# A change to a kernel

A Trainium2 kernel in raw Bass. Each change is traced through the code before it is run; then its result is given, and at the end why.

## The inputs

From the reference program:

~~~python
kernel_name = 'mk_conv_seq_d2_conv_nchw256_r2_a0c261'
~~~

The reference program's inputs, by name, type and shape:

~~~text
x: float32 [8, 128, 64, 64]
L0_conv_sa_wq: float32 [128, 128]
L0_conv_sa_wk: float32 [128, 128]
L0_conv_sa_wv: float32 [128, 128]
L0_conv_sa_wf: float32 [128, 128]
L0_conv_sa_bf: float32 [128]
L0_conv_ca_wq: float32 [128, 128]
L0_conv_ca_wk: float32 [128, 128]
L0_conv_ca_wv: float32 [128, 128]
L0_conv_ca_wf: float32 [128, 128]
L0_conv_ca_bf: float32 [128]
L0_conv_ln_self_g: float32 [128]
L0_conv_ln_self_b: float32 [128]
L0_conv_ln_cross_g: float32 [128]
L0_conv_ln_cross_b: float32 [128]
L0_conv_ffn_w1: float32 [128, 512]
L0_conv_ffn_b1: float32 [512]
L0_conv_ffn_w2: float32 [512, 128]
L0_conv_ffn_b2: float32 [128]
L0_conv_ln_out_g: float32 [128]
L0_conv_ln_out_b: float32 [128]
L1_conv_weight: float32 [128, 128, 3, 3]
L1_conv_gamma: float32 [128]
L1_conv_beta: float32 [128]
~~~

## The kernel

This version passes the check below. Parts that the changes do not touch are left out, as marked.

~~~python
from contextlib import ExitStack
from collections import namedtuple
import concourse.bass as bass
from concourse import mybir
ALU = mybir.AluOpType
ACT = mybir.ActivationFunctionType
AX = mybir.AxisListType
F32 = mybir.dt.float32
F16 = mybir.dt.float16
BF16 = mybir.dt.bfloat16
IMAGES, C, H, W = 8, 128, 64, 64
WIN = 8
TOK = WIN * WIN
HEADS = 8
DH = C // HEADS
STRIPS = H // WIN
SW = WIN * W
PAIRS = SW // (2 * TOK)
DOWN = 4
LH = H // DOWN
LT = LH * LH
LPAIRS = LT // (2 * TOK)
STRIDE = WIN // DOWN
KP = LH - STRIDE + WIN
DF = 512
FB = DF // C
VC = 96
MAP = W + 2
TAPS = 9
EPS = 1e-5
QS = DH ** -0.5
CHUNK = 1024
CHUNKS = H * W // CHUNK
PER = STRIPS // 2
Unit = namedtuple("Unit", "kind half par no pairs body crosses image i")
def attention_conv(nc, x, wq, wk, wv, wf, bias_rows, gains, shifts, b1, w1, w2, convw, bn, consts, out):
    with ExitStack() as ctx:
        def sb(name, shape, dt=F32):
            return ctx.enter_context(nc.sbuf_tensor(name, shape, dt))
        def bank(name):
            return ctx.enter_context(nc.psum_tensor(name, [128, 512], F32))
        def sem(name):
            return ctx.enter_context(nc.semaphore(name))
        self_out = nc.dram_tensor("self_out", (IMAGES * STRIPS, C, SW), F32, kind="Internal").ap()
        ffn_out = nc.dram_tensor("ffn_out", (IMAGES, C, H * W), F32, kind="Internal").ap()
# ... lines 46 to 54 left out
        headmask = sb("headmask", [128, 4])
# ... lines 56 to 64 left out
        xself = sb("xself", [128, 2, SW])
# ... lines 66 to 68 left out
        qc_hi = sb("qc_hi", [128, 8 * TOK], F16)
        qc_lo = sb("qc_lo", [128, 8 * TOK], F16)
        qm_hi = sb("qm_hi", [128, 2, 8, 4, TOK], F16)
        qm_lo = sb("qm_lo", [128, 2, 8, 4, TOK], F16)
# ... lines 73 to 94 left out
        smap = sb("smap", [128, MAP, MAP], BF16)
        yconv = sb("yconv", [128, IMAGES * H * W], F16)
        ystats = sb("ystats", [128, IMAGES * STRIPS, 6])
# ... lines 98 to 100 left out
        ps_proj, ps_hid, ps_max, ps_o, ps_t, ps_y = (
            bank(n) for n in ("ps_proj", "ps_hid", "ps_max", "ps_o", "ps_t", "ps_y"))
# ... lines 103 to 105 left out
        s_xself_in = [sem("s_xself_in0"), sem("s_xself_in1")]
# ... lines 107 to 116 left out
        s_rstd2 = sem("s_rstd2")
        s_q = sem("s_q")
        s_k = sem("s_k")
        s_v = sem("s_v")
        s_proj_free = sem("s_proj_free")
        s_qhi = sem("s_qhi")
        s_qm = sem("s_qm")
        s_khi = sem("s_khi")
        s_ot = sem("s_ot")
        s_oT = sem("s_oT")
        s_y = sem("s_y")
        s_stats = sem("s_stats")
        s_mv = sem("s_mv")
# ... lines 130 to 144 left out
        s_relu = sem("s_relu")
# ... lines 146 to 152 left out
        s_sign = sem("s_sign")
# ... lines 154 to 159 left out
        s_conv = sem("s_conv")
        s_yconv = sem("s_yconv")
        s_ystats = sem("s_ystats")
# ... lines 163 to 166 left out
        s_sum = sem("s_sum")
        def pair_at(units, n):
            for u in units:
                if u is None or n < u.pairs:
                    return None if u is None else (u, n)
                n -= u.pairs
        def head(do, u):
            do("gather", u)
            for stage in ("queries", "keys", "values"):
                do(stage, u)
            do("rough", u, 0)
            do("scores", u, 0)
            do("rough", u, 1)
        ends_mixed = {
            "cross": ({0: ((), ("turn",), ("project",)), 1: (("apply",), (), ("spread",)),
                       2: ((), ("hidden0",), ("hidden1",)), 3: ((), ("hidden2",), ("hidden3",))},
                      {0: ((), ("hidden4",), ()), 1: (("apply2",), (), ("out",))}),
            "self": ({2: ((), ("turn",), ("project",)), 3: (("apply",), (), ("spread",))},
                     {0: ((), (), ("pool",))})}
        ends_narrow = {
            "cross": ({0: ((), ("turn",), ("project",)), 1: (("apply",), (), ("spread",)), 2: ((), ("hidden0",), ()),
                       3: ((), ("hidden1", "hidden2"), ("hidden3", "hidden4"))},
                      {0: (("apply2",), ("out",), ())}),
            "self": ({0: ((), ("turn",), ("project",)), 1: (("apply",), (), ("spread",)), 2: ((), ("pool",), ())},
                     {})}
        def run_unit(do, u, older, before, after, narrow):
            starts = {1: ("queries", "keys"), 2: ("values",)} if narrow else {
                0: ("queries",), 1: ("keys",), 2: ("values",)}
            tables = ends_narrow if narrow else ends_mixed
            def ends(k, place):
                for unit_of, distance in ((older, 1), (before, 0)):
                    if unit_of is not None:
                        for stage in tables[unit_of.kind][distance].get(k, ((), (), ()))[place]:
                            do(stage, unit_of)
            for k in range(u.pairs):
                nxt = pair_at((u, after), k + 1)
                over = pair_at((u, after), k + 2)
                if nxt:
                    do("scores", *nxt)
                if over:
                    do("rough", *over)
                ends(k, 0)
                if after and k == 0:
                    do("gather", after)
                if after:
                    for stage in starts.get(k, ()):
                        do(stage, after)
                ends(k, 1)
                do("weigh", u, k)
                ends(k, 2)
        def unit(kind, half, par, no, body, crosses, image, i):
            return Unit(kind, half, par, no, LPAIRS if kind == "low" else PAIRS, body, crosses, image, i)
        def strips_of_image(do, fori, units_at):
            def body(i):
                units = units_at(i)
                earlier = units_at(i - 1)[-2:] if not (type(i) is int and i == 0) else [None, None]
                later = units_at(i + 1)[0] if not (type(i) is int and i == PER - 1) else None
                row = earlier + units + [later]
                for n in range(2, len(row) - 1):
                    run_unit(do, row[n], row[n - 2], row[n - 1], row[n + 1], len(units) == 2)
            head(do, units_at(0)[0])
            body(0)
            with fori(0, PER - 2) as i:
                body(i + 1)
            body(PER - 1)
            return units_at(PER - 1)[-2:]
        def finish(do, older, last, low, image):
            strips = list(range(STRIPS)) if image is not None else []
            def some_conv(count):
                for _ in range(min(count, len(strips))):
                    do("conv", image, strips.pop(0))
            if older.kind == "cross":
                if last.kind == "self":
                    do("hidden4", older)
                do("apply2", older)
                do("out", older)
            do("turn", last)
            do("project", last)
            if last.kind == "cross":
                do("apply", last)
                do("spread", last)
                for b in range(FB + 1):
                    do(f"hidden{b}", last)
                do("apply2", last)
                do("out", last)
                some_conv(STRIPS)
                return
            some_conv(1)
            do("apply", last)
            do("spread", last)
            do("pool", last)
            some_conv(1)
            do("make_low", low)
            do("queries", low)
            some_conv(1)
            do("keys", low)
            do("values", low)
            do("rough", low, 0)
            some_conv(1)
            do("scores", low, 0)
            do("rough", low, 1)
            do("scores", low, 1)
            do("weigh", low, 0)
            do("weigh", low, 1)
            some_conv(1)
            do("turn", low)
            do("project", low)
            some_conv(1)
            do("apply", low)
            do("spread", low)
            some_conv(STRIPS)
            do("pad_low", low)
        def walk(fori, do):
            per_image = 2 * STRIPS + 1
            older, last = strips_of_image(do, fori, lambda i: [
                unit("self", h, h, i * 2 + h, i, 0, 0, i) for h in range(2)])
            finish(do, older, last, unit("low", 0, 0, STRIPS, 0, 0, 0, 0), None)
            with fori(0, IMAGES - 1) as n:
                def pairs_of_units(i):
                    no = n * per_image + (i * 4 + (STRIPS + 1))
                    bc = n * PER + i
                    return [unit("cross" if u % 2 == 0 else "self", u // 2, u % 2, no + u,
                                 bc if u % 2 == 0 else bc + PER, bc * 2 + (u + 1) // 2, n, i) for u in range(4)]
                older, last = strips_of_image(do, fori, pairs_of_units)
                finish(do, older, last,
                       unit("low", 0, 0, n * per_image + (3 * STRIPS + 1), n + 1, n * STRIPS + STRIPS, n, 0), n)
            older, last = strips_of_image(do, fori, lambda i: [
                unit("cross", h, h, i * 2 + (h + STRIPS + 1 + (IMAGES - 1) * per_image), i + (IMAGES - 1) * PER,
                     (i + (IMAGES - 1) * PER) * 2 + h, IMAGES - 1, i) for h in range(2)])
            finish(do, older, last, None, IMAGES - 1)
        def telling(stages):
            return lambda stage, *what: stages[stage](*what) if stage in stages else None
        def loads_after(u):
            if u.kind == "low" or (type(u.no) is int and u.no < 2):
                return None
            narrow = type(u.image) is int
            return u.no - 1 if narrow else u.no - 3
        def step(u):
            return PAIRS // u.pairs
        def pair_no(u, k):
            return u.no * PAIRS + k * step(u)
        def query_source(u):
            return xlow[:, :] if u.kind == "low" else (xself if u.kind == "self" else xcross)[:, u.half, :]
        def key_source(u):
            return xpatch[:, u.half, :] if u.kind == "cross" else query_source(u)
        def which(u):
            return 1 if u.kind == "cross" else 0
# ... lines 314 to 326 left out
        def _(sp):
            for to, src in setup_loads:
                sp.dma_start(to, src).then_inc(s_setup, 16)
            sp.wait_ge(s_prep_v, 2)
            for r in range(PAIRS):
                for part, src in ((0, brow_hi), (1, brow_lo)):
                    sp.dma_start(brow[part:part + 1, :, r, :],
                                 src[:, :].rearrange("p (a c) -> p a c", a=3)).then_inc(s_brow, 16)
            def load_tokens(u):
                strip = bass.ds(u.body * 2 + u.half, 1)
                if loads_after(u) is not None:
                    sp.wait_ge(s_y, loads_after(u))
                if u.kind == "self":
                    sp.dma_start(xself[:, u.half, :], x[strip, :, :].rearrange("a c t -> (a c) t")
                                 ).then_inc(s_xself_in[u.half], 16)
                if u.kind == "cross":
                    sp.wait_ge(s_self_stored[u.half], u.body * 16 + 16)
                    sp.dma_start(xcross[:, u.half, :], self_out[strip, :, :].rearrange("a c t -> (a c) t")
                                 ).then_inc(s_xcross[u.half], 16)
            walk(nc.sync.Fori, telling({"queries": load_tokens}))
            for h in range(2):
                sp.wait_ge(s_x2_stored[h], 16 * IMAGES * PER)
            def chunk(dram, image, q):
                return dram[bass.ds(image, 1), :, q * CHUNK:(q + 1) * CHUNK].rearrange("a c t -> (a c) t")
            def load(image, q):
                sp.wait_ge(s_last_out[q], image * 16)
                sp.dma_start(lastx[:, q, :], chunk(ffn_out, image, q)).then_inc(s_last_in[q], 16)
            def store(image, q):
                sp.wait_ge(s_sum, image * CHUNKS + q + 1)
                sp.dma_start(chunk(out, image, q), lastx[:, q, :]).then_inc(s_last_out[q], 16)
# ... lines 357 to 366 left out
            for q in range(CHUNKS):
                sp.wait_ge(s_last_out[q], 16 * IMAGES)
        @block.tensor
        def _(pe):
            mm = nc.tensor.matmul
            def project(u, kind):
                w = (wq_sb if kind == "q" else wk_sb)[:, which(u), :]
                src = (query_source(u) if kind == "q" else key_source(u)).rearrange(
                    "c (p w t) -> c p w t", w=2, t=TOK)
                n = u.pairs * TOK
                for g in range(2):
                    for win in range(2):
                        last = mm(ps_proj[64 * win:64 * win + 64, g * n:(g + 1) * n], w[:, 64 * g:64 * g + 64],
                                  src[:, :, win, :], start=True, stop=True, skip_group_check=True)
                last.then_inc(s_q if kind == "q" else s_k, 1)
            def project_q(u):
                if u.kind == "self":
                    pe.wait_ge(s_xself_in[u.half], u.body * 16 + 16)
                elif u.kind == "cross":
                    pe.wait_ge(s_xcross[u.half], u.body * 16 + 16)
                else:
                    pe.wait_ge(s_xlow, u.body + 1)
                pe.wait_ge(s_proj_free, u.no * 3)
                project(u, "q")
            def project_k(u):
                if u.kind == "cross":
                    pe.wait_ge(s_xpatch, u.body * 2 + (u.half + 1))
                pe.wait_ge(s_proj_free, u.no * 3 + 1)
                project(u, "k")
            def project_v(u):
                pe.wait_ge(s_proj_free, u.no * 3 + 2)
                src = key_source(u)
                for p in range(u.pairs):
                    last = mm(ps_proj[:, C * p:C * p + C], src[:, C * p:C * p + C], wv_sb[:, which(u), :],
                              start=True, stop=True, skip_group_check=True)
                last.then_inc(s_v, 1)
            def rough_scores(u, k):
                if k == 0:
                    pe.wait_ge(s_qm, u.no + 1)
                    pe.wait_ge(s_khi, u.no + 1)
                for j in range(4):
                    a = (j // 2) * u.pairs + k
                    last = mm(ps_max[:, 128 * j:128 * j + 128],
                              qm_hi[:, u.par, a, 2 * (j % 2):2 * (j % 2) + 2, :].rearrange("p h t -> p (h t)"),
                              ks_hi[:, u.par, a, :, :].rearrange("p w t -> p (w t)"),
                              start=True, stop=True, skip_group_check=True)
                last.then_inc(s_max, step(u))
            def scores(u, k):
                ps = ps_s[k % 2]
                if k == 0:
                    pe.wait_ge(s_proj_free, u.no * 3 + 2)
                for g in range(2):
                    a = g * u.pairs + k
                    for n, (kk, qq) in enumerate(((ks_hi, qm_hi), (ks_hi, qm_lo), (ks_lo, qm_hi))):
                        mm(ps[:, 256 * g:256 * g + 256], kk[:, u.par, a, :, :].rearrange("p w t -> p (w t)"),
                           qq[:, u.par, a, :, :].rearrange("p h t -> p (h t)"),
                           start=(g == 0 and n == 0), stop=False, skip_group_check=True)
                pe.wait_ge(s_negb, pair_no(u, k) + step(u))
                for j in range(4):
                    last = mm(ps[:, 128 * j:128 * j + 128],
                              negmax_b[:, k % 2, 2 * j:2 * j + 2, :].rearrange("p w t -> p (w t)"),
                              identb[:, :], start=False, stop=True, skip_group_check=True)
                last.then_inc(s_s, step(u))
            def weigh(u, k):
                if k == 0:
                    pe.wait_ge(s_proj_free, u.no * 3 + 3)
                pe.wait_ge(s_prob, pair_no(u, k) + step(u))
                pe.wait_ge(s_on, pair_no(u, k))
                for j in range(4):
                    last = mm(ps_o[:, VC * j:VC * j + VC], prob[:, k % 2, 128 * j:128 * j + 128],
                              vb[:, u.par, 4 * k + j, :], start=True, stop=True, skip_group_check=True)
                last.then_inc(s_pv, step(u))
            def turn_heads(u):
                pe.wait_ge(s_on, u.no * PAIRS + PAIRS)
                pe.wait_ge(s_xt_out, u.no)
                pe.wait_ge(s_sign, u.crosses)
                for p in range(u.pairs):
                    last = mm(ps_t[:, C * p:C * p + C], onorm[:, u.par, p, :], ident[:, :], is_transpose=True,
                              start=True, stop=True, skip_group_check=True)
                last.then_inc(s_ot, 1)
                residual(u, query_source(u), which(u))
            def residual(u, src, bias):
                for p in range(u.pairs):
                    mm(ps_y[:, C * p:C * p + C], src[:, C * p:C * p + C], ident[:, :], is_transpose=True,
                       start=(p == 0), stop=False, skip_group_check=True)
                mm(ps_y[:, 0:C * u.pairs], ones2[:, :],
                   brow[:, bias, 0:u.pairs, :].rearrange("p a c -> p (a c)"), start=False, stop=False,
                   skip_group_check=True)
            def project_out(u):
                pe.wait_ge(s_oT, u.no + 1)
                for p in range(u.pairs):
                    last = mm(ps_y[:, C * p:C * p + C], oT[:, C * p:C * p + C], wf_sb[:, which(u), :],
                              start=False, stop=True, skip_group_check=True)
                last.then_inc(s_y, 1)
            def turn_tokens(pairs, done):
                for p in range(pairs):
                    last = mm(ps_t[:, C * p:C * p + C], xn[:, C * p:C * p + C], ident[:, :], is_transpose=True,
                              start=True, stop=True, skip_group_check=True)
                last.then_inc(done, 1)
            def spread(u):
                pe.wait_ge(s_xn, u.no + 1)
                turn_tokens(u.pairs, s_xt)
            def hidden(u, b):
                if b == 0:
                    pe.wait_ge(s_xt_out, u.no + 1)
                    pe.wait_ge(s_yconv, u.image * STRIPS)
                pe.wait_ge(s_relu, u.crosses * FB + b)
                if b < FB:
                    mm(ps_hid[:, :], w1_sb[:, C * b:C * b + C], xf[:, :], start=True, stop=True,
                       skip_group_check=True).then_inc(s_hid, 1)
                if b == 0:
                    residual(u, xf, 2)
                else:
                    for p in range(PAIRS):
                        last = mm(ps_y[:, C * p:C * p + C], hid[:, b - 1, C * p:C * p + C], w2_sb[:, b - 1, :],
                                  start=False, stop=(b == FB), skip_group_check=True)
                if b == FB:
                    last.then_inc(s_y2, 1)
            def turn_out(u):
                pe.wait_ge(s_xn2, u.crosses + 1)
                turn_tokens(PAIRS, s_xt2)
            def conv(image, s):
                if s == 0:
                    pe.wait_ge(s_sign, image * STRIPS + STRIPS)
                    pe.wait_ge(s_relu, image * STRIPS * FB + STRIPS * FB)
                else:
                    pe.wait_ge(s_yconv, image * STRIPS + s)
                for t in range(TAPS):
                    dy, dx = t // 3, t % 3
                    last = mm(ps_hid[:, :].rearrange("p (r w) -> p r w", r=WIN), convs[:, t, :],
                              smap[:, WIN * s + dy:WIN * s + dy + WIN, dx:dx + W],
                              start=(t == 0), stop=(t == TAPS - 1), skip_group_check=True)
                last.then_inc(s_conv, 1)
            pe.wait_ge(s_setup, 16 * len(setup_loads))
            pe.wait_ge(s_brow, 16 * 2 * PAIRS)
            pe.wait_ge(s_prep_v, 3)
            pe.wait_ge(s_prep_a, 1)
# ... lines 504 to 510 left out
                "out": turn_out, "conv": conv}))
        @block.scalar
        def _(act):
            activation = nc.scalar.activation
            def take_q(u):
                act.wait_ge(s_q, u.no + 1)
                n = 2 * u.pairs * TOK
                activation(qc_hi[:, 0:n], ps_proj[:, 0:n], ACT.Identity, scale=QS).then_inc(s_qhi, 1)
            def take_k(u):
                act.wait_ge(s_k, u.no + 1)
                a = 2 * u.pairs
                for win in range(2):
                    r = slice(64 * win, 64 * win + 64)
                    last = activation(ks_hi[r, u.par, 0:a, win, :],
                                      ps_proj[r, 0:a * TOK].rearrange("p (a t) -> p a t", a=a), ACT.Identity)
                last.then_inc(s_khi, 1)
            def take_v(u):
                act.wait_ge(s_v, u.no + 1)
                a = 4 * u.pairs
                for win in range(2):
                    r = slice(64 * win, 64 * win + 64)
                    last = activation(vb[r, u.par, 0:a, 32 * win:32 * win + 32],
                                      ps_proj[r, 0:a * 32].rearrange("p (a t) -> p a t", a=a), ACT.Identity)
                last.then_inc(s_proj_free, 1)
            def exponentials(u, k):
                act.wait_ge(s_s, pair_no(u, k) + step(u))
                activation(prob[:, k % 2, :], ps_s[k % 2][:, :], ACT.Exp).then_inc(s_prob, step(u))
            def take_turned(u):
                act.wait_ge(s_ot, u.no + 1)
                n = u.pairs * C
                src = ps_t[:, 0:n].rearrange("p (a h t) -> p a h t", h=2, t=TOK)
                to = oT[:, 0:n].rearrange("p (a w t) -> p a w t", w=2, t=TOK)
                for win in range(2):
                    for h2 in range(2):
                        last = activation(to[64 * h2:64 * h2 + 64, :, win, :], src[64 * win:64 * win + 64, :, h2, :],
                                          ACT.Identity)
                last.then_inc(s_oT, 1)
            def take_output(u):
                act.wait_ge(s_xt, u.no + 1)
                if u.kind == "self":
                    act.wait_ge(s_self_stored[u.half], u.body * 16)
                    act.wait_ge(s_colsum, u.body * 2 + u.half)
                    to = xa[:, u.half, :]
                elif u.kind == "cross":
                    to = xf[:, :]
                else:
                    act.wait_ge(s_kv0, u.body)
                    to = low_out[:, :]
                m = which(u)
                activation(to, ps_t[:, 0:u.pairs * C], ACT.Identity, bias=shift[:, m:m + 1],
                           scale=gain[:, m:m + 1]).then_inc(s_xt_out, 1)
            def store_self(u):
                act.wait_ge(s_xt_out, u.no + 1)
                act.dma_start(self_out[bass.ds(u.body * 2 + u.half, 1), :, :].rearrange("a c t -> (a c) t"),
                              xa[:, u.half, :]).then_inc(s_self_stored[u.half], 16)
            def take_hidden(u, b):
                act.wait_ge(s_hid, u.crosses * FB + b + 1)
                activation(hid[:, b, :], ps_hid[:, :], ACT.Relu, bias=b1_sb[:, b:b + 1]).then_inc(s_relu, 1)
            def take_out(u):
                act.wait_ge(s_xt2, u.crosses + 1)
                act.wait_ge(s_x2_stored[u.half], u.body * 16)
                src = ps_t[:, :].rearrange("p (v r w) -> p v r w", v=WIN, r=WIN)
                activation(x2[:, u.half, :].rearrange("p (r v w) -> p v r w", r=WIN, v=WIN), src, ACT.Identity,
                           bias=shift[:, 2:3], scale=gain[:, 2:3]).then_inc(s_x2, 1)
                act.wait_ge(s_conv, u.image * STRIPS)
                rows = smap[:, bass.ds(u.i * 2 * WIN + (u.half * WIN + 1), WIN), 1:1 + W]
                activation(rows.rearrange("p r (v w) -> p v r w", v=WIN), src, ACT.Sign,
                           bias=shift[:, 2:3], scale=gain[:, 2:3]).then_inc(s_sign, 1)
                act.wait_ge(s_x2, u.crosses + 1)
                act.dma_start(ffn_out[bass.ds(u.image, 1), :, bass.ds(u.i * 2 * SW + u.half * SW, SW)
                                      ].rearrange("a c t -> (a c) t"),
                              x2[:, u.half, :]).then_inc(s_x2_stored[u.half], 16)
            def take_conv(image, s):
                act.wait_ge(s_conv, image * STRIPS + s + 1)
                activation(yconv[:, bass.ds(image * H * W + s * SW, SW)], ps_hid[:, :], ACT.Identity
                           ).then_inc(s_yconv, 1)
            act.wait_ge(s_setup, 16 * len(setup_loads))
            activation(convs[:, :, :].rearrange("p a b -> p (a b)"),
                       hid[:, 0:3, :].rearrange("p a b -> p (a b)")[:, 0:TAPS * C], ACT.Sign).then_inc(s_prep_a, 1)
            act.wait_ge(s_prep_v, 3)
            act.wait_ge(s_prep_g, 2)
            act.wait_ge(s_prep_a, 1)
            walk(nc.scalar.Fori, telling({
                "queries": take_q, "keys": take_k, "values": take_v, "scores": exponentials, "turn": take_turned,
# ... lines 595 to 597 left out
                "conv": take_conv}))
            act.wait_ge(s_bnab, 3)
            with nc.scalar.Fori(0, IMAGES) as i:
                for q in range(CHUNKS):
                    act.wait_ge(s_sum, i * CHUNKS + (q - 1) if q else i * CHUNKS)
                    activation(lasty[:, q % 2, :], yconv[:, bass.ds(i * H * W + q * CHUNK, CHUNK)], ACT.Identity,
                               bias=bnv[:, 6:7], scale=bnv[:, 4:5]).then_inc(s_affine, 1)
        @block.vector
        def _(dve):
            v = nc.vector
            def split_q(u):
                dve.wait_ge(s_qhi, u.no + 1)
                a = 2 * u.pairs
                v.scalar_tensor_tensor(out=qc_lo[:, 0:a * TOK], in0=ps_proj[:, 0:a * TOK], scalar=QS,
                                       in1=qc_hi[:, 0:a * TOK], op0=ALU.mult, op1=ALU.subtract
                                       ).then_inc(s_proj_free, 1)
                dve.wait_ge(s_proj_free, u.no * 3 + 1)
                for src, to in ((qc_hi, qm_hi), (qc_lo, qm_lo)):
                    for h in range(4):
                        last = v.tensor_scalar(to[:, u.par, 0:a, h, :],
                                               src[:, 0:a * TOK].rearrange("p (a t) -> p a t", a=a),
                                               headmask[:, h:h + 1], None, ALU.mult)
                last.then_inc(s_qm, 1)
            def split_k(u):
                dve.wait_ge(s_khi, u.no + 1)
                a = 2 * u.pairs
                for win in range(2):
                    r = slice(64 * win, 64 * win + 64)
                    last = v.tensor_tensor(ks_lo[r, u.par, 0:a, win, :],
                                           ps_proj[r, 0:a * TOK].rearrange("p (a t) -> p a t", a=a),
                                           ks_hi[r, u.par, 0:a, win, :], ALU.subtract)
                last.then_inc(s_proj_free, 1)
            def maxima(u, k):
                dve.wait_ge(s_max, pair_no(u, k) + step(u))
                v.tensor_reduce(negmax[:, k % 2, :], ps_max[:, :].rearrange("p (a t) -> p a t", t=TOK), AX.X,
                                ALU.max, negate=True).then_inc(s_neg, step(u))
                dve.wait_ge(s_neg, pair_no(u, k) + step(u))
                v.tensor_copy(negmax_b[:, k % 2, :, :],
                              negmax[:, k % 2, :].unsqueeze(2).to_broadcast([128, 8, TOK])
                              ).then_inc(s_negb, step(u))
            def normalise(u, k):
                dve.wait_ge(s_pv, pair_no(u, k) + step(u))
                blocks = ps_o[:, 0:4 * VC].rearrange("p (j c) -> p j c", j=4)
                v.reciprocal(rden[:, k % 2, :, :], blocks[:, :, 64:66]).then_inc(s_rden, step(u))
                dve.wait_ge(s_rden, pair_no(u, k) + step(u))
                for h2 in range(2):
                    r = slice(64 * h2, 64 * h2 + 64)
                    last = v.tensor_tensor(
                        onorm[r, u.par, k, :].rearrange("p (w j d) -> p j w d", w=2, j=4),
                        blocks[r, :, 0:64].rearrange("p j (w h d) -> p j w h d", w=2, h=2)[:, :, :, h2, :],
                        rden[r, k % 2, :, :].unsqueeze(3).to_broadcast([64, 4, 2, DH]), ALU.mult)
                last.then_inc(s_on, step(u))
            def norm_stats(pairs, count, done, stats_done, mv_done):
                dve.wait_ge(done, count)
                for p in range(pairs):
                    last = v.bn_stats(stats[:, p, :], ps_y[:, C * p:C * p + C])
                last.then_inc(stats_done, 1)
                dve.wait_ge(stats_done, count)
                dve.sem_inc(s_aggr, 1)
                for p in range(pairs):
                    last = v.bn_aggr(mv[:, p, :], stats[:, p, :])
                last.then_inc(mv_done, 1)
            def norm_apply(pairs, count, rstd_done, done):
                dve.wait_ge(rstd_done, count)
                for p in range(pairs):
                    last = v.tensor_scalar(xn[:, C * p:C * p + C], ps_y[:, C * p:C * p + C], mv[:, p, 0:1],
                                           rstd[:, p:p + 1], ALU.subtract, ALU.mult)
                last.then_inc(done, 1)
            def stats1(u):
                norm_stats(u.pairs, u.no + 1, s_y, s_stats, s_mv)
            def apply1(u):
                norm_apply(u.pairs, u.no + 1, s_rstd, s_xn)
            def stats2(u):
                norm_stats(PAIRS, u.crosses + 1, s_y2, s_stats2, s_mv2)
            def apply2(u):
                norm_apply(PAIRS, u.crosses + 1, s_rstd2, s_xn2)
            def pool(u):
                strip = u.body * 2 + u.half
                dve.wait_ge(s_xt_out, u.no + 1)
                dve.wait_ge(s_pooled, strip)
                v.tensor_reduce(colsum[:, :], xa[:, u.half, :].rearrange("p (a f) -> p a f", f=DOWN), AX.X,
                                ALU.add).then_inc(s_colsum, 1)
                dve.wait_ge(s_colsum, strip + 1)
                v.tensor_reduce(low_sum[:, bass.ds(u.i * 2 + u.half, 1), :].rearrange("p a (w c) -> p (a w) c", c=2),
                                colsum[:, :].rearrange("p (w r c) -> p w c r", r=DOWN, c=2), AX.X,
                                ALU.add).then_inc(s_pooled, 1)
            def make_low(low):
                dve.wait_ge(s_pooled, low.body * STRIPS + STRIPS)
                q = LH // WIN
                for wi in range(q):
                    last = v.tensor_scalar(
                        xlow[:, :].rearrange("p (a b s t) -> p a b s t", a=q, b=q, s=4)[:, wi, :, :, :],
                        low_sum[:, 4 * wi:4 * wi + 4, :].rearrange("p s (b t) -> p b s t", b=q),
                        1.0 / (DOWN * DOWN), None, ALU.mult)
                last.then_inc(s_xlow, 1)
            def pad_low(low):
                dve.wait_ge(s_xt_out, low.no + 1)
                dve.wait_ge(s_xpatch, low.body * STRIPS)
                q = LH // WIN
                for wi in range(q):
# ... lines 698 to 703 left out
                                src[:, q * wi + wj, :, :, r, :])
                last.then_inc(s_kv0, 1)
                dve.wait_ge(s_kv0, low.body + 1)
                v.tensor_copy(kvpad[:, 0:LH, LH:KP], kvpad[:, 0:LH, 0:KP - LH]).then_inc(s_kv1, 1)
                dve.wait_ge(s_kv1, low.body + 1)
                v.tensor_copy(kvpad[:, LH:KP, :], kvpad[:, 0:KP - LH, :]).then_inc(s_kv, 1)
            def conv_stats(image, s):
                dve.wait_ge(s_yconv, image * STRIPS + s + 1)
                v.bn_stats(ystats[:, bass.ds(image * STRIPS + s, 1), :].rearrange("p a b -> p (a b)"),
                           yconv[:, bass.ds(image * H * W + s * SW, SW)]).then_inc(s_ystats, 1)
            dve.wait_ge(s_setup, 16 * len(setup_loads))
            v.tensor_copy(brow_hi[:, :], brow_f[:, :]).then_inc(s_prep_v, 1)
            dve.wait_ge(s_prep_v, 1)
            v.tensor_tensor(brow_lo[:, :], brow_f[:, :], brow_hi[:, :], ALU.subtract).then_inc(s_prep_v, 1)
            v.tensor_copy(ones2[:, :], ones2_f[:, :])
            v.tensor_copy(identb[:, :], ident[:, :])
# ... lines 720 to 723 left out
            walk(nc.vector.Fori, telling({
                "queries": split_q, "keys": split_k, "rough": maxima, "weigh": normalise, "project": stats1,
                "apply": apply1, "hidden4": stats2, "apply2": apply2, "pool": pool, "make_low": make_low,
                "pad_low": pad_low, "conv": conv_stats}))
            dve.wait_ge(s_ystats, IMAGES * STRIPS)
            v.bn_aggr(bnv[:, 0:2], ystats[:, :, :].rearrange("p a b -> p (a b)")).then_inc(s_bn, 1)
            dve.wait_ge(s_bnr, 2)
            v.tensor_tensor(bnv[:, 4:5], bnv[:, 3:4], bn_sb[:, 0:1], ALU.mult).then_inc(s_bnab, 1)
            dve.wait_ge(s_bnab, 1)
            v.tensor_tensor(bnv[:, 5:6], bnv[:, 0:1], bnv[:, 4:5], ALU.mult).then_inc(s_bnab, 1)
            dve.wait_ge(s_bnab, 2)
            v.tensor_tensor(bnv[:, 6:7], bn_sb[:, 1:2], bnv[:, 5:6], ALU.subtract).then_inc(s_bnab, 1)
# ... lines 736 to 740 left out
        @block.gpsimd
        def _(pool):
            g = nc.gpsimd
            def inv_sqrt(pairs, count, mv_done, var_done, rstd_done):
                pool.wait_ge(mv_done, count)
                g.tensor_tensor(vareps[:, 0:pairs], mv[:, 0:pairs, 1], eps[:, 0:pairs], ALU.add).then_inc(var_done, 1)
                pool.wait_ge(var_done, count)
                g.tensor_tensor(rstd[:, 0:pairs], vareps[:, 0:pairs], half_neg[:, 0:pairs], ALU.pow
                                ).then_inc(rstd_done, 1)
            def rstd1(u):
                inv_sqrt(u.pairs, u.no + 1, s_mv, s_var, s_rstd)
            def rstd2(u):
                inv_sqrt(PAIRS, u.crosses + 1, s_mv2, s_var2, s_rstd2)
            def gather(u):
                if u.kind != "cross":
                    return
                pool.wait_ge(s_kv, u.image + 1)
                pool.wait_ge(s_y, loads_after(u))
                pool.sem_inc(s_gather, 1)
                rows = kvpad[:, bass.ds(u.i * 2 * STRIDE + u.half * STRIDE, WIN), :]
                for win in range(STRIPS):
                    last = g.tensor_copy(
                        xpatch[:, u.half, TOK * win:TOK * win + TOK].rearrange("p (r c) -> p r c", r=WIN),
                        rows[:, :, STRIDE * win:STRIDE * win + WIN])
                last.then_inc(s_xpatch, 1)
# ... lines 766 to 777 left out
def kernel(**inputs):
# ... lines 779 to 808 left out
    for name, t in arrays.items():
        t = np.ascontiguousarray(t)
        maps["in_" + name] = t
        args[name] = nc.dram_tensor("in_" + name, t.shape, F32, kind="ExternalInput").ap()
    out = nc.dram_tensor("out_0", (IMAGES, C, H * W), F32, kind="ExternalOutput").ap()
# ... lines 814 to 817 left out
~~~

## The check

Each version is built for the chip and then run in the instruction-level simulator with its race detector on. The run must end, and the outputs must be finite and agree with the reference within bounds. A version can fail by a data race, a semaphore race, a deadlock, NaN or inf, wrong values, a read of memory that it has not written, or a refusal by the build. The simulator fills memory that was never written with NaN and refuses most reads of bytes that still belong to an earlier tile.

## Change 1, to the kernel above

~~~diff
--- before.py
+++ after.py
@@ -120,7 +120,8 @@
         s_v = sem("s_v")
         s_proj_free = sem("s_proj_free")
         s_qhi = sem("s_qhi")
-        s_qm = sem("s_qm")
+        s_qm_hi = sem("s_qm_hi")
+        s_qm_lo = sem("s_qm_lo")
         s_khi = sem("s_khi")
         s_ot = sem("s_ot")
         s_oT = sem("s_oT")
@@ -170,23 +171,35 @@
                 if u is None or n < u.pairs:
                     return None if u is None else (u, n)
                 n -= u.pairs
-        def head(do, u):
+        def head(do, u, low):
+            if low is not None and u.kind == "cross":
+                do("apply", low)
+                do("spread", low)
+                do("pad_low", low)
+                low = None
             do("gather", u)
-            for stage in ("queries", "keys", "values"):
-                do(stage, u)
+            do("queries", u)
+            if low is not None:
+                do("apply", low)
+            do("keys", u)
+            if low is not None:
+                do("spread", low)
+            do("values", u)
+            if low is not None:
+                do("pad_low", low)
             do("rough", u, 0)
             do("scores", u, 0)
             do("rough", u, 1)
         ends_mixed = {
             "cross": ({0: ((), ("turn",), ("project",)), 1: (("apply",), (), ("spread",)),
                        2: ((), ("hidden0",), ("hidden1",)), 3: ((), ("hidden2",), ("hidden3",))},
-                      {0: ((), ("hidden4",), ()), 1: (("apply2",), (), ("out",))}),
+                      {0: ((), ("hidden4",), ()), 1: (("apply2",), (), ("out",)), 3: ((), ("conv",), ())}),
             "self": ({2: ((), ("turn",), ("project",)), 3: (("apply",), (), ("spread",))},
                      {0: ((), (), ("pool",))})}
         ends_narrow = {
             "cross": ({0: ((), ("turn",), ("project",)), 1: (("apply",), (), ("spread",)), 2: ((), ("hidden0",), ()),
                        3: ((), ("hidden1", "hidden2"), ("hidden3", "hidden4"))},
-                      {0: (("apply2",), ("out",), ())}),
+                      {0: (("apply2",), ("out",), ()), 1: ((), ("conv",), ())}),
             "self": ({0: ((), ("turn",), ("project",)), 1: (("apply",), (), ("spread",)), 2: ((), ("pool",), ())},
                      {})}
         def run_unit(do, u, older, before, after, narrow):
@@ -197,15 +210,20 @@
                 for unit_of, distance in ((older, 1), (before, 0)):
                     if unit_of is not None:
                         for stage in tables[unit_of.kind][distance].get(k, ((), (), ()))[place]:
-                            do(stage, unit_of)
+                            if stage != "conv":
+                                do(stage, unit_of)
+                            elif not narrow and not (type(unit_of.i) is int and unit_of.i + unit_of.half == 0):
+                                do("conv", unit_of, unit_of.i * 2 + (unit_of.half - 1))
+                            elif narrow and unit_of.half == 1:
+                                do("conv", unit_of, unit_of.i)
             for k in range(u.pairs):
                 nxt = pair_at((u, after), k + 1)
                 over = pair_at((u, after), k + 2)
+                ends(k, 0)
                 if nxt:
                     do("scores", *nxt)
                 if over:
                     do("rough", *over)
-                ends(k, 0)
                 if after and k == 0:
                     do("gather", after)
                 if after:
@@ -216,7 +234,7 @@
                 ends(k, 2)
         def unit(kind, half, par, no, body, crosses, image, i):
             return Unit(kind, half, par, no, LPAIRS if kind == "low" else PAIRS, body, crosses, image, i)
-        def strips_of_image(do, fori, units_at):
+        def strips_of_image(do, fori, low, units_at):
             def body(i):
                 units = units_at(i)
                 earlier = units_at(i - 1)[-2:] if not (type(i) is int and i == 0) else [None, None]
@@ -224,76 +242,90 @@
                 row = earlier + units + [later]
                 for n in range(2, len(row) - 1):
                     run_unit(do, row[n], row[n - 2], row[n - 1], row[n + 1], len(units) == 2)
-            head(do, units_at(0)[0])
+            head(do, units_at(0)[0], low)
             body(0)
             with fori(0, PER - 2) as i:
                 body(i + 1)
             body(PER - 1)
             return units_at(PER - 1)[-2:]
-        def finish(do, older, last, low, image):
-            strips = list(range(STRIPS)) if image is not None else []
-            def some_conv(count):
-                for _ in range(min(count, len(strips))):
-                    do("conv", image, strips.pop(0))
-            if older.kind == "cross":
-                if last.kind == "self":
-                    do("hidden4", older)
-                do("apply2", older)
-                do("out", older)
-            do("turn", last)
-            do("project", last)
+        def finish(do, older, last, low):
+            if last.kind == "self":
+                for stage in ("turn", "project", "apply", "spread", "pool"):
+                    do(stage, last)
+                ends = []
+            elif low is not None:
+                do("pool", older)
+                ends = ["turn", "project", "apply", "spread", "hidden0", "hidden1", "hidden2", "hidden3", "hidden4"]
+            else:
+                for stage in ("apply2", "out"):
+                    do(stage, older)
+                for strip, stage in enumerate(("turn", "project", "apply"), PER - 1):
+                    do(stage, last)
+                    do("conv", older, strip)
+                for stage in ("spread", "hidden0", "hidden1", "hidden2", "hidden3", "hidden4", "apply2", "out"):
+                    do(stage, last)
+                for strip in range(2 * PER - 2, STRIPS):
+                    do("conv", last, strip)
+                return
+            def end():
+                if ends:
+                    do(ends.pop(0), last)
+            end()
+            do("make_low", low)
+            do("queries", low)
+            end()
+            end()
+            do("keys", low)
+            end()
+            do("values", low)
+            end()
+            do("rough", low, 0)
+            end()
+            do("scores", low, 0)
+            do("rough", low, 1)
+            end()
+            do("scores", low, 1)
+            end()
+            do("weigh", low, 0)
+            end()
+            do("weigh", low, 1)
             if last.kind == "cross":
-                do("apply", last)
-                do("spread", last)
-                for b in range(FB + 1):
-                    do(f"hidden{b}", last)
                 do("apply2", last)
                 do("out", last)
-                some_conv(STRIPS)
-                return
-            some_conv(1)
-            do("apply", last)
-            do("spread", last)
-            do("pool", last)
-            some_conv(1)
-            do("make_low", low)
-            do("queries", low)
-            some_conv(1)
-            do("keys", low)
-            do("values", low)
-            do("rough", low, 0)
-            some_conv(1)
-            do("scores", low, 0)
-            do("rough", low, 1)
-            do("scores", low, 1)
-            do("weigh", low, 0)
-            do("weigh", low, 1)
-            some_conv(1)
             do("turn", low)
+            if last.kind == "cross":
+                do("conv", last, STRIPS - 2)
             do("project", low)
-            some_conv(1)
-            do("apply", low)
-            do("spread", low)
-            some_conv(STRIPS)
-            do("pad_low", low)
+            if last.kind == "cross":
+                do("conv", last, STRIPS - 1)
         def walk(fori, do):
             per_image = 2 * STRIPS + 1
-            older, last = strips_of_image(do, fori, lambda i: [
+            older, last = strips_of_image(do, fori, None, lambda i: [
                 unit("self", h, h, i * 2 + h, i, 0, 0, i) for h in range(2)])
-            finish(do, older, last, unit("low", 0, 0, STRIPS, 0, 0, 0, 0), None)
+            low = unit("low", 0, 0, STRIPS, 0, 0, 0, 0)
+            finish(do, older, last, low)
             with fori(0, IMAGES - 1) as n:
                 def pairs_of_units(i):
                     no = n * per_image + (i * 4 + (STRIPS + 1))
                     bc = n * PER + i
-                    return [unit("cross" if u % 2 == 0 else "self", u // 2, u % 2, no + u,
-                                 bc if u % 2 == 0 else bc + PER, bc * 2 + (u + 1) // 2, n, i) for u in range(4)]
-                older, last = strips_of_image(do, fori, pairs_of_units)
-                finish(do, older, last,
-                       unit("low", 0, 0, n * per_image + (3 * STRIPS + 1), n + 1, n * STRIPS + STRIPS, n, 0), n)
-            older, last = strips_of_image(do, fori, lambda i: [
+                    return [unit("self" if u % 2 == 0 else "cross", u // 2, u % 2, no + u,
+                                 bc + PER if u % 2 == 0 else bc, bc * 2 + u // 2, n, i) for u in range(4)]
+                low = unit("low", 0, 0, n * per_image + STRIPS, n, n * STRIPS, n, 0)
+                older, last = strips_of_image(do, fori, low, pairs_of_units)
+                finish(do, older, last, unit("low", 0, 0, n * per_image + (3 * STRIPS + 1), n + 1,
+                                             n * STRIPS + STRIPS, n, 0))
+            low = unit("low", 0, 0, (IMAGES - 1) * per_image + STRIPS, IMAGES - 1, (IMAGES - 1) * STRIPS,
+                       IMAGES - 1, 0)
+            older, last = strips_of_image(do, fori, low, lambda i: [
                 unit("cross", h, h, i * 2 + (h + STRIPS + 1 + (IMAGES - 1) * per_image), i + (IMAGES - 1) * PER,
                      (i + (IMAGES - 1) * PER) * 2 + h, IMAGES - 1, i) for h in range(2)])
-            finish(do, older, last, None, IMAGES - 1)
+            finish(do, older, last, None)
+        def convolved(u):
+            if type(u.image) is int:
+                return u.image * STRIPS + (2 * PER - 2 if type(u.i) is int and u.i * 2 + u.half == STRIPS - 1 else u.i)
+            if type(u.i) is int and u.i == 0:
+                return u.image * STRIPS
+            return u.image * STRIPS + (u.i * 2 + (u.half - 1))
         def telling(stages):
             return lambda stage, *what: stages[stage](*what) if stage in stages else None
         def loads_after(u):
@@ -402,7 +434,7 @@
                 last.then_inc(s_v, 1)
             def rough_scores(u, k):
                 if k == 0:
-                    pe.wait_ge(s_qm, u.no + 1)
+                    pe.wait_ge(s_qm_hi, u.no + 1)
                     pe.wait_ge(s_khi, u.no + 1)
                 for j in range(4):
                     a = (j // 2) * u.pairs + k
@@ -414,6 +446,7 @@
             def scores(u, k):
                 ps = ps_s[k % 2]
                 if k == 0:
+                    pe.wait_ge(s_qm_lo, u.no + 1)
                     pe.wait_ge(s_proj_free, u.no * 3 + 2)
                 for g in range(2):
                     a = g * u.pairs + k
@@ -469,7 +502,7 @@
             def hidden(u, b):
                 if b == 0:
                     pe.wait_ge(s_xt_out, u.no + 1)
-                    pe.wait_ge(s_yconv, u.image * STRIPS)
+                    pe.wait_ge(s_yconv, convolved(u))
                 pe.wait_ge(s_relu, u.crosses * FB + b)
                 if b < FB:
                     mm(ps_hid[:, :], w1_sb[:, C * b:C * b + C], xf[:, :], start=True, stop=True,
@@ -485,16 +518,14 @@
             def turn_out(u):
                 pe.wait_ge(s_xn2, u.crosses + 1)
                 turn_tokens(PAIRS, s_xt2)
-            def conv(image, s):
-                if s == 0:
-                    pe.wait_ge(s_sign, image * STRIPS + STRIPS)
-                    pe.wait_ge(s_relu, image * STRIPS * FB + STRIPS * FB)
-                else:
-                    pe.wait_ge(s_yconv, image * STRIPS + s)
+            def conv(u, strip):
+                pe.wait_ge(s_sign, u.image * STRIPS + (strip + (1 if type(strip) is int and strip == STRIPS - 1 else 2)))
+                pe.wait_ge(s_relu, u.crosses * FB + FB)
+                pe.wait_ge(s_yconv, u.image * STRIPS + strip)
                 for t in range(TAPS):
                     dy, dx = t // 3, t % 3
                     last = mm(ps_hid[:, :].rearrange("p (r w) -> p r w", r=WIN), convs[:, t, :],
-                              smap[:, WIN * s + dy:WIN * s + dy + WIN, dx:dx + W],
+                              smap[:, bass.ds(strip * WIN + dy, WIN), dx:dx + W],
                               start=(t == 0), stop=(t == TAPS - 1), skip_group_check=True)
                 last.then_inc(s_conv, 1)
             pe.wait_ge(s_setup, 16 * len(setup_loads))
@@ -514,8 +545,14 @@
             activation = nc.scalar.activation
             def take_q(u):
                 act.wait_ge(s_q, u.no + 1)
-                n = 2 * u.pairs * TOK
-                activation(qc_hi[:, 0:n], ps_proj[:, 0:n], ACT.Identity, scale=QS).then_inc(s_qhi, 1)
+                a = 2 * u.pairs
+                activation(qc_hi[:, 0:a * TOK], ps_proj[:, 0:a * TOK], ACT.Identity, scale=QS).then_inc(s_qhi, 1)
+                act.wait_ge(s_qhi, u.no + 1)
+                for h in range(4):
+                    last = activation(qm_hi[:, u.par, 0:a, h, :],
+                                      qc_hi[:, 0:a * TOK].rearrange("p (a t) -> p a t", a=a), ACT.Identity,
+                                      scale=headmask[:, h:h + 1])
+                last.then_inc(s_qm_hi, 1)
             def take_k(u):
                 act.wait_ge(s_k, u.no + 1)
                 a = 2 * u.pairs
@@ -580,9 +617,9 @@
                 act.dma_start(ffn_out[bass.ds(u.image, 1), :, bass.ds(u.i * 2 * SW + u.half * SW, SW)
                                       ].rearrange("a c t -> (a c) t"),
                               x2[:, u.half, :]).then_inc(s_x2_stored[u.half], 16)
-            def take_conv(image, s):
-                act.wait_ge(s_conv, image * STRIPS + s + 1)
-                activation(yconv[:, bass.ds(image * H * W + s * SW, SW)], ps_hid[:, :], ACT.Identity
+            def take_conv(u, strip):
+                act.wait_ge(s_conv, u.image * STRIPS + (strip + 1))
+                activation(yconv[:, bass.ds(u.image * H * W + strip * SW, SW)], ps_hid[:, :], ACT.Identity
                            ).then_inc(s_yconv, 1)
             act.wait_ge(s_setup, 16 * len(setup_loads))
             activation(convs[:, :, :].rearrange("p a b -> p (a b)"),
@@ -612,12 +649,11 @@
                                        in1=qc_hi[:, 0:a * TOK], op0=ALU.mult, op1=ALU.subtract
                                        ).then_inc(s_proj_free, 1)
                 dve.wait_ge(s_proj_free, u.no * 3 + 1)
-                for src, to in ((qc_hi, qm_hi), (qc_lo, qm_lo)):
-                    for h in range(4):
-                        last = v.tensor_scalar(to[:, u.par, 0:a, h, :],
-                                               src[:, 0:a * TOK].rearrange("p (a t) -> p a t", a=a),
-                                               headmask[:, h:h + 1], None, ALU.mult)
-                last.then_inc(s_qm, 1)
+                for h in range(4):
+                    last = v.tensor_scalar(qm_lo[:, u.par, 0:a, h, :],
+                                           qc_lo[:, 0:a * TOK].rearrange("p (a t) -> p a t", a=a),
+                                           headmask[:, h:h + 1], None, ALU.mult)
+                last.then_inc(s_qm_lo, 1)
             def split_k(u):
                 dve.wait_ge(s_khi, u.no + 1)
                 a = 2 * u.pairs
@@ -707,10 +743,10 @@
                 v.tensor_copy(kvpad[:, 0:LH, LH:KP], kvpad[:, 0:LH, 0:KP - LH]).then_inc(s_kv1, 1)
                 dve.wait_ge(s_kv1, low.body + 1)
                 v.tensor_copy(kvpad[:, LH:KP, :], kvpad[:, 0:KP - LH, :]).then_inc(s_kv, 1)
-            def conv_stats(image, s):
-                dve.wait_ge(s_yconv, image * STRIPS + s + 1)
-                v.bn_stats(ystats[:, bass.ds(image * STRIPS + s, 1), :].rearrange("p a b -> p (a b)"),
-                           yconv[:, bass.ds(image * H * W + s * SW, SW)]).then_inc(s_ystats, 1)
+            def conv_stats(u, strip):
+                dve.wait_ge(s_yconv, u.image * STRIPS + (strip + 1))
+                v.bn_stats(ystats[:, bass.ds(u.image * STRIPS + strip, 1), :].rearrange("p a b -> p (a b)"),
+                           yconv[:, bass.ds(u.image * H * W + strip * SW, SW)]).then_inc(s_ystats, 1)
             dve.wait_ge(s_setup, 16 * len(setup_loads))
             v.tensor_copy(brow_hi[:, :], brow_f[:, :]).then_inc(s_prep_v, 1)
             dve.wait_ge(s_prep_v, 1)
~~~

### Trace

1. Hunks in order.
 - `s_qm` becomes `s_qm_hi` and `s_qm_lo`.
 - `head` takes `low` and issues its `apply`, `spread`, `pad_low`.
 - The `ends` tables gain `conv`; `ends(k, 0)` moves ahead of `scores` and `rough`.
 - `strips_of_image` passes `low`; `finish` is rewritten (ps_t, ps_y, ps_hid).
 - `walk` swaps the mixed order to self, cross, self, cross, with new `body` and `crosses`; xself, xcross and xpatch indices follow.
 - `convolved` is new and is used in `hidden`.
 - PE `conv`, ACT `take_conv` and DVE `conv_stats` take a unit and a strip (smap, yconv, ystats).
 - `take_q` writes qm_hi on ACT; `split_q` keeps only qm_lo.

2. Query split. ACT increments `s_qhi`, waits for `s_qhi` at `u.no + 1`, then reads qc_hi with `scale=headmask[:, h:h + 1]`. Both operands are SBUF and `[128, 1]` is a legal ACT scale. Does anything overwrite qm_hi while PE reads it? Parity 0 of unit 2 was last read by unit 0's scores, issued on PE before `project_q(2)`. The Trainium skill's TensorE page has matmuls complete in program order, and ACT waits for `s_q`, so the write follows the read. The low unit and its successor share parity 0, but low's `weigh` precedes the successor's `queries`. `rough_scores` waits for `s_qm_hi`, and `scores` waits for `s_qm_lo` before its qm_lo reads. Closed.

3. Is qc_hi overwritten while DVE reads it? `project_q(u+1)` waits for `s_proj_free` at `3(u+1)`, which includes the increment of the `scalar_tensor_tensor`, now its only DVE reader. Closed.

4. `ends(k, 0)` moved. Place 0 holds only `apply` and `apply2`. Does DVE block on something PE has yet to issue? `project` of that unit was issued at k=0 or at k=2 of the run, and `apply` comes at k=1 or k=3; `hidden4` at k=0 precedes `apply2` at k=1. No cycle arises on the printed engines.

5. New counts in `walk`. For n=0, i=0 the units are self half 0 (no 9), cross half 0 (no 10), self half 1 (no 11), cross half 1 (no 12). `crosses` is 0, 0, 1, 1, which is the number of crosses before each. `turn_heads` waits for `s_sign` at `u.crosses`; for no 11 that is 1, and `out` of no 10 comes at k=1 of run 12, ahead of `turn` of 11 at k=2. Consistent.

6. The conv schedule in the mixed loop. Cross m of an image issues `conv` for strip m-1 at k=3 of the run in which it is `older`. It waits for `s_sign` at strip+2 = m+1, met by its own `out` at k=1. `hidden0` of cross m waits for `convolved` = m-1 strips; strips 0 to m-2 are done by then. For m=0 and m=1 the value is 0. At the end, `finish` adds strips 6 and 7 after m=7's `out`; strip 7 waits for 8 signs. Counts agree.

7. The narrow last image. Half-1 units of i=0, 1, 2 issue strips 0, 1, 2 while they are `older`; `finish` issues 3, 4, 5, then 6, 7. `convolved` for unit 7 is 2*4-2 = 6, and strips 0 to 5 are issued before its `hidden0`. For i=3, half 0 it is 3. Agrees.

8. Loads under the new order. `loads_after` is unchanged: `narrow = type(u.image) is int`, `return u.no - 1 if narrow else u.no - 3`. In the mixed loop `image` is the `fori` variable `n`, so the distance is 3. Does this protect the xself slot that self units overwrite?
 - Steady state: self half 0 at i=1 is no 13, waits for `s_y` at 10; the slot's previous user is no 9, whose residual is covered by `s_y` reaching 10. Good.
 - Next image: self half 0 is no 26, waits for 23; previous user no 21. Good.
 - First mixed unit: no 9, self half 0, waits for `s_y` at 6. Its slot's previous user is self half 0 with i=3, no 6 (the first image has no = 2i+h; no 8 is low).

9. Following no 9. `s_y` at 6 means `project_out` of units 0 to 5 completed. Unit 6's last read of `xself[:, 0, :]` is in `turn_heads`, `residual(u, query_source(u), which(u))`, and unit 6 increments `s_y` to 7 only afterwards. Under the old order no 9 was a cross and no 10 was the self half 0, waiting for 7, which did cover unit 6.

10. Is there another order on SP? `load_tokens` for unit 7 (narrow) also waits for `s_y` at 6. The low unit's call waits for nothing and loads nothing. Then unit 9 waits for 6, already met, and issues `sp.dma_start(xself[:, u.half, :], ...)`. A self unit has no `s_self_stored` wait, and `s_xself_in` is only raised here. The `Fori` on SP carries no printed wait on PE. So the DMA goes out right behind unit 7's load.

11. Timing on PE. `s_y` reaches 6 during run 6, k=0, when unit 5 is projected. Unit 6's `turn` with its residual comes in run 7, k=0, after unit 6's remaining pairs of rough, scores and weigh. Moreover, PE's progress into run 7 is not waited for by this DMA anywhere. The write to xself half 0 and the residual's transposes of the same bytes have no ordering semaphore.

12. The other first-image slots: no 11 (self half 1) waits for 8 and its predecessor is no 7, covered. No 10 and no 12 are the first users of xcross. Only no 9 is exposed.

13. Low tail: `head` issues `apply`, `spread`, `pad_low` of low around the new unit's queries, and `turn` of no 9 waits for `s_xt_out` at 9, so ps_t and ps_y of low are released first. Part of `pad_low` is left out; its printed waits on `s_xt_out` and `s_xpatch` suit the counts.

14. Weighing. The conv counts, the query split and the sign counts hold. The fault is the refill of `xself[:, 0, :]` for no 9 one unit too early, in conflict with unit 6's residual on every schedule. The detector should report it before the resulting wrong values are compared; a data race is forecast.

Verdict before the run: it fails with a data race (chance of passing: 4 in 100).

### Result

The version failed with a data race.

~~~text
RaceCondition: Single-core race (core 0)
READ(xself) without proper synchronization with prior op WRITE(xself) that updates s_xself_in0 to 80, but this READ only waited on s_xself_in0 >= 64. The prior op is SDMA packets on HWDGE queue of SP (qSPDynamicHW) engines 0,1,2,3,4,5,6,7,8,9,10,11,12,13,14,15 (#39 on engine 0).
Prior Instruction I-141 :  SP DMACopy out=[dt.float32@xself_set:[[1024, 128], [1, 512]], R64[SP_bcreg0_lo:SP_bcreg0_hi]] in=[dt.float32@in_x_set:R[SP_tmp_139][[512, 128], [1, 512]], R64[SP_bcreg0_lo:SP_bcreg0_hi]] queue=qSPDynamicHW mode=Copy oob_is_err=True cce_op=AluOpType.bypass single_packet=False ant_dge_precooked=True  update:S[s_xself_in0]+=16
Current Instruction I-1227 :  PE Matmult out=[dt.float32@ps_y_set:[[512, 128], [1, 128]]] in=[dt.float32@ident_set:[[128, 128], [1, 128]], dt.float32@xself_set:[[1024, 128], [1, 128]]] start_tensor_calc=True stop_tensor_calc=False is_transpose=True tile_size=(128, 128) tile_position=(0, 0) 
~~~

## Trying a fix

Steps 9 to 11 found this. The prior write, raising `s_xself_in0` to 80, is unit 9's DMA (body 4). The PE `Matmult` that waited for only 64 is unit 6's residual (body 3). `loads_after` lets the refill go at `s_y` 6; it must supply 7.

~~~diff
--- before.py
+++ after.py
@@ -333,5 +333,8 @@
                 return None
             narrow = type(u.image) is int
-            return u.no - 1 if narrow else u.no - 3
+            if narrow:
+                return u.no - 1
+            first = u.kind == "self" and u.half == 0 and type(u.i) is int and u.i == 0
+            return u.no - 2 if first else u.no - 3
         def step(u):
             return PAIRS // u.pairs
~~~

Unit 9 now waits for `s_y` 7, raised by unit 6's `project_out` behind its residual in PE order. In the next image unit 26 waits for 24, which unit 23 supplies in run 24, well before unit 26's queries, so no cycle arises. Other refills of `xself`, `xcross` and `xpatch` already cover their previous users. The new conv counts also agree. What remains is a second fault in the left-out dispatch lines or the rewritten tail. Chance of passing: 82 in 100.

The patched version passed the check.

The pass confirms that a wait for `s_y` at 7 orders unit 9's load behind unit 6's residual in the simulator; the patched version was not run on a chip. The patch cures the fault and keeps the whole change. In later images the wait is one count higher than before, which the slot does not need: unit 26 now waits for 24 where 23 already covered user 21. The printed lines show no other refill to mend.

## Why change 1 failed

A refill must be ordered after the last read by the slot's previous user; here only its wait for `s_y` can do that. For `xself` that read is the transpose in `residual`, and the covering increment is that unit's `project_out`, issued behind it on PE. Before the change the first mixed unit was a cross, so the distance of 3 was enough for the self unit behind it.

A chip would be harmed too (not run): the Trainium skill's architecture page says engines synchronise only through semaphores, and none holds this DMA back until the residual has read. The likely result is a residual taken from the wrong strip.

The trace in hindsight. The forecast before the change was run named the real cause. Steps 8 to 11 decided it and hold. Recounted and agreeing: no 13 waits for 10, no 26 waited for 23 against user 21, no 11 waits for 8 against user 7. The convolution and sign counts of steps 5 to 7 also agree, and the patched version keeps those lines and passes, which settles them for the simulator only. Step 13 leaned partly on left-out lines of `pad_low`.

To carry over. When units of a schedule are reordered, recompute each reload's wait, also at the seam between two loops: find the slot's previous user by number and check that the waits put the reload after that user's last read.
